# A change to a kernel

A Trainium2 kernel in raw Bass. Each change is traced through the code before it is run; then its result is given, and at the end why.

## The kernel

This version passes the check below. Parts that the changes do not touch are left out, as marked.

~~~python
from contextlib import ExitStack
import concourse.bass as bass
from concourse import mybir
P = 128
ALU = mybir.AluOpType
ACT = mybir.ActivationFunctionType
AX = mybir.AxisListType
# ... lines 8 to 13 stand in the diff
    if isinstance(value, int) and value <= 0:
        return
    eng.wait_ge(semaphore, value)
def at_least_apart(eng, semaphore, value, passed):
    at_least(eng, semaphore, value)
    if not isinstance(value, int):
        eng.sem_inc(passed, 1)
class Chain:
    def __init__(self, eng, semaphore, per_step=0):
        self.eng, self.semaphore, self.per_step = eng, semaphore, per_step
        self.base, self.n = 0, 0
    def start(self, step):
        self.base, self.n = step * self.per_step, 0
    def inc(self, ins):
        self.n += 1
        ins.then_inc(self.semaphore, 1)
    def wait(self):
        at_least(self.eng, self.semaphore, self.base + self.n)
    def link(self, ins):
        self.inc(ins)
        self.wait()
    def end(self):
        assert self.n == self.per_step
def pipeline(eng, steps, unroll, stages):
    rounds = steps // unroll
    assert rounds * unroll == steps and rounds >= 2
    last = max(lag for lag, _ in stages)
    assert last <= unroll
    def peeled(step):
        for lag, stage in stages:
            if 0 <= step - lag < steps:
                stage((step - lag) // unroll, (step - lag) % unroll)
    for step in range(unroll):
        peeled(step)
    if rounds > 2:
        with eng.Fori(1, rounds - 1) as r:
            for slot in range(unroll):
                for lag, stage in stages:
                    back = (slot - lag) // unroll
                    stage(r + back if back else r, (slot - lag) % unroll)
    for step in range(steps - unroll, steps + last):
        peeled(step)
def gnn_kernel(nc, x, src, dst, edge_attr, W1, b1, W2, b2, W1a, b1a, g1a, be1a, W2a, b2a,
               W1b, b1b, g1b, be1b, W2b, b2b, out):
    N, C = x.shape
    E = src.shape[0]
    HID = W1a.shape[1]
    assert C == 64 and HID == 128
    J = 4
    BLK = P * J
    CO = 2048
    NCO = -(-E // CO)
    EP = NCO * CO
# ... lines 67 to 73 stand in the diff
    assert NODE_P * NI == N and NBLK % 8 == 0 and HB % 4 == 0
    FULL_CO = E // CO
    LAST_BLK = E // BLK
    TAIL = E - LAST_BLK * BLK
    assert LAST_BLK == NBLK - 1 and TAIL % J == 0 and TAIL > 0
# ... lines 79 to 89 stand in the diff
    recv_table = dram("recv_table", (NP, C))
    send_table = dram("send_table", (NP, C))
    recv_edges = dram("recv_edges", (EP, C))
    max_edges = dram("max_edges", (EP, C))
    norm_table = dram("norm_table", (NP, C))
    hid_edges = dram("hid_edges", (NBLK // 2, P, 2 * BLK))
    sum_edges = dram("sum_edges", (EP, HID))
    stack = ExitStack()
    with stack:
        def tensor(scope, name, shape, dt=F32):
            return scope.enter_context(nc.sbuf_tensor(name, shape, dt))
        def banks(scope, name, shape, dt=F32):
            return scope.enter_context(nc.psum_tensor(name, shape, dt))
        def sem(name):
            phase_sems.append(nc.alloc_semaphore(name))
            return phase_sems[-1]
# ... lines 106 to 110 left out
        nodes = tensor(stack, "nodes", [P, NI, C])
        norm_deg = tensor(stack, "norm_deg", [P, NI, C + 1])
        src_cols = tensor(stack, "src_cols", [P, NBLK, J], I32)
        ident = tensor(stack, "ident", [P, P])
# ... lines 115 to 118 left out
        mids = tensor(stack, "mids", [P, 2], I32)
        sel2 = tensor(stack, "sel2", [2, P], BF16)
        def norm_step(chain, k, stats, small, var_made, dev_made, made, result):
# ... lines 122 to 125 left out
            chain.wait()
            total, gap, var, dev, mean, inv, square, both = (small[:, q, :] for q in range(8))
            chain.inc(nc.vector.tensor_tensor(total, stats[:, :, 1], stats[:, :, 4], ALU.add))
            chain.inc(nc.vector.tensor_tensor(gap, stats[:, :, 1], stats[:, :, 4], ALU.subtract))
            chain.link(nc.vector.tensor_tensor(both, stats[:, :, 2], stats[:, :, 5], ALU.add))
            chain.inc(nc.vector.scalar_tensor_tensor(out=square, in0=gap, scalar=0.25, in1=gap, op0=ALU.mult, op1=ALU.mult))
            chain.link(nc.vector.tensor_scalar(both, both, 1.0 / C, EPS, ALU.mult, ALU.add))
            nc.vector.tensor_tensor(var, both, square, ALU.add).then_inc(var_made, 1)
            chain.inc(nc.vector.tensor_scalar(mean, total, 0.5, None, ALU.mult))
            at_least(dve, dev_made, k + 1)
            chain.link(nc.vector.reciprocal(inv, dev))
            chain.end()
            for i in range(NB):
                nc.vector.tensor_scalar(result(i), nodes[:, bass.ds(k * NB + i, 1), :].rearrange("p a c -> p (a c)"),
                                        mean[:, i:i + 1], inv[:, i:i + 1], ALU.subtract, ALU.mult).then_inc(made, 1)
        NORM_LINKS = NB + 7
        def affine_of_norm(chain, root_ready, root_made, stats, sums, gain, shift, g, be):
            chain.link(nc.vector.bn_aggr(sums[:, 0:2], stats))
            nc.vector.tensor_scalar(sums[:, 2:3], sums[:, 1:2], EPS, None, ALU.add).then_inc(root_ready, 1)
            chain.eng.wait_ge(root_made, 1)
            chain.link(nc.vector.reciprocal(sums[:, 4:5], sums[:, 3:4]))
            chain.link(nc.vector.tensor_tensor(gain, g, sums[:, 4:5], ALU.mult))
            chain.link(nc.vector.tensor_tensor(sums[:, 5:6], sums[:, 0:1], gain, ALU.mult))
# ... lines 149 to 177 stand in the diff
            second = tensor(s1, "second", [P, NI])
            mids_f = tensor(s1, "mids_f", [P, 2])
            start_idx = tensor(s1, "start_idx", [P, NI], I32)
            mid_row = tensor(s1, "mid_row", [P, C])
            e_const = tensor(s1, "e_const", [1, P])
            w_ab = tensor(s1, "w_ab", [P, 2 * C])
            b1_all = tensor(s1, "b1_all", [P, C])
            recv_sb = tensor(s1, "recv_sb", [P, NI, C])
            send_sb = tensor(s1, "send_sb", [P, NI, C])
            stats = tensor(s1, "stats", [P, NB, 6])
            small = tensor(s1, "small", [P, 8, NB])
            normed = tensor(s1, "normed", [P, 2, NB, C])
            normed_t = tensor(s1, "normed_t", [P, 2, NB // 2, P])
# ... lines 191 to 209 stand in the diff
            var_made, dev_made, normed_made, normed_turned, normed_copied, ab_made = (
# ... lines 211 to 274 stand in the diff
                pool.wait_ge(consts, 3)
                nc.gpsimd.affine_select(out=ident[:, :], in_=ident[:, :], compare_op=ALU.not_equal, fill=1.0, base=0,
                                        pattern=[[-1, P]], channel_multiplier=1).then_inc(consts, 1)
                nc.gpsimd.affine_select(out=sel2[:, :], in_=sel2[:, :], compare_op=ALU.is_ge, fill=0.0, base=0,
                                        pattern=[[1, P]], channel_multiplier=-C).then_inc(consts, 1)
# ... lines 280 to 301 stand in the diff
                                            bounds_check=EP - 1, oob_is_err=False).then_inc(scattered, 16)
                pool.wait_ge(tables_out, 32)
                pool.wait_ge(mid_in, 16)
                pool.indirect_dma_start(out=mid_row[:, :], out_offset=None, in_=recv_table,
                                        in_offset=bass.IndirectOffsetOnAxis(ap=mids[:, 1:2], axis=0)).then_inc(mid_gathered, 16)
# ... lines 307 to 316 stand in the diff
                    at_least(pe, normed_made, NB * (k + 1))
                    at_least(pe, normed_copied, k)
                    for q in range(NB // 2):
                        mm = nc.tensor.transpose(ps_t[:, q, :], normed[:, s, 2 * q:2 * q + 2, :].rearrange("p a c -> p (a c)"), ident[:, :])
                    mm.then_inc(normed_turned, 1)
                def product(r, s):
                    k = r * 2 + s
                    at_least(pe, normed_copied, k + 1)
                    at_least(pe, recv_made, k)
                    at_least(pe, send_made, k)
                    for i in range(NB):
                        h = (i % 2) * C
                        mm = nc.tensor.matmul(ps_ab[:, i % 2, i // 2, :], normed_t[h:h + C, s, i // 2, :], w_ab[h:h + C, :], start=True, stop=True)
                    mm.then_inc(ab_made, 1)
                pipeline(pe, NSTEP, 2, [(0, turn), (1, product)])
                for g in range(4):
                    rows = min(P, NBLK - g * P)
                    pe.wait_ge(src_f_made, g + 1)
                    at_least(pe, src_made, g)
                    for j in range(J):
                        mm = nc.tensor.transpose(ps_src[:, j, 0:rows], src_rows_f[0:rows, g, j::J], ident[0:rows, 0:rows])
# ... lines 338 to 343 stand in the diff
                def copy_turned(r, s):
                    k = r * 2 + s
                    at_least(act, normed_turned, k + 1)
                    at_least(act, ab_made, k - 1)
                    nc.scalar.activation(normed_t[:, s, :, :], ps_t[:, 0:NB // 2, :], ACT.Relu).then_inc(normed_copied, 1)
                def copy_send(r, s):
                    at_least(act, ab_made, r * 2 + s + 1)
# ... lines 351 to 421 stand in the diff
                    norm_step(norm_chain, k, stats, small, var_made, dev_made, normed_made, lambda i: normed[:, s, i, :])
                def add_bias(r, s):
                    k = r * 2 + s
                    at_least(dve, send_made, k + 1)
# ... lines 426 to 432 stand in the diff
                        once.link(nc.vector.tensor_tensor(second[:, :], second[:, :], add[:, :], ALU.add))
                    once.link(nc.vector.scalar_tensor_tensor(out=result[:, :], in0=edges, scalar=2.0, in1=second[:, :],
                                                             op0=ALU.mult, op1=ALU.add))
                dve.wait_ge(start_made, NSTEP + 1)
                once.inc(nc.vector.tensor_copy(start2[:, 0:NI], start_f[:, :]))
                dve.wait_ge(starts_in, 16)
                once.wait()
                once.link(nc.vector.tensor_tensor(degree[:, :], start2[:, 1:NI + 1], start2[:, 0:NI], ALU.subtract))
                once.link(nc.vector.tensor_scalar(has_edge[:, :], degree[:, :], 0.5, None, ALU.is_gt))
                once.link(nc.vector.tensor_scalar(skip[:, :], has_edge[:, :], -OUT_OF_RANGE, OUT_OF_RANGE, ALU.mult, ALU.add))
                to_row(skip, start2[:, 0:NI], skip)
                nc.vector.tensor_copy(start_idx[:, :], skip[:, :]).then_inc(idx_made, 1)
                nc.vector.tensor_copy(norm_deg[:, :, C], degree[:, :])
                once.link(nc.vector.tensor_scalar(last_edge[:, :], start2[:, 1:NI + 1], -1.0, 0.0, ALU.add, ALU.max))
# ... lines 447 to 449 left out
                dve.wait_ge(mid_in, 16)
                once.link(nc.vector.tensor_copy(mids_f[:, :], mids[:, :]))
                once.link(nc.vector.tensor_scalar(spans[:, :], node_f[:, :], mids_f[:, 0:1], None, ALU.is_equal))
# ... lines 453 to 455 left out
                dve.wait_ge(src_in, 16 * 5)
                for g in range(4):
                    nc.vector.tensor_copy(src_rows_f[:, g, :], src_rows[:, g, :]).then_inc(src_f_made, 1)
                for g in range(4):
                    rows = min(P, NBLK - g * P)
                    dve.wait_ge(src_turned, g + 1)
                    nc.vector.tensor_copy(src_cols[:, g * P:g * P + rows, :],
                                          ps_src[:, :, 0:rows].rearrange("p j b -> p b j")).then_inc(src_made, 1)
        end_phase()
        with ExitStack() as s2:
# ... lines 466 to 490 left out
            pool_passed, dve_passed = sem("pool_passed2"), sem("dve_passed2")
            block = s2.enter_context(nc.Block())
            @block.sync
            def _(sp):
# ... lines 495 to 500 left out
                def load(r, s):
                    k = r * U + s
                    at_least(sp, recv_turned, k - U + 1)
                    sp.dma_start(recv_in[:, s, :, :].rearrange("p j c -> p (j c)"), recv_v[:, bass.ds(k, 1), :].rearrange("p a f -> p (a f)")).then_inc(loaded[s], 16)
                    at_least(sp, mask_spread, k - U + 1)
                    sp.dma_start(mask_in[:, s, :], mask_v[:, bass.ds(k, 1), :].rearrange("t a c -> t (a c)")).then_inc(loaded[s], 16)
                def store(r, s):
                    k = r * U + s
                    at_least(sp, rows_made, k + 1)
                    sp.dma_start(max_v[:, bass.ds(k, 1), :].rearrange("p a f -> p (a f)"), max_rows[:, s, :]).then_inc(stored[s], 16)
# ... lines 511 to 514 left out
            def _(pool):
                cols = src_cols[:, :, :].rearrange("p (t k) j -> p t (k j)", t=2)
                nc.gpsimd.memset(w2_twice[:, :], 0.0).then_inc(w2_clear, 1)
                def gather(r, s):
                    k = r * U + s
                    if s % 2 == 0:
                        at_least(pool, gathered[s], 16 * 2 * J * r)
                        at_least(pool, gathered[s + 1], 16 * 2 * J * r)
                        nc.gpsimd.tensor_copy(send_idx[:, s // 2, :, :], cols[:, :, bass.ds(k * J, 2 * J)]).then_inc(idx_copied, 1)
                        at_least(pool, idx_copied, r * (U // 2) + s // 2 + 1)
                    at_least_apart(pool, send_turned, k - U + 1, pool_passed)
                    for t in range(2):
                        for j in range(J):
                            col = (s % 2) * J + j
                            pool.indirect_dma_start(out=send_in[:, s, j, t, :], out_offset=None, in_=send_table,
                                                    in_offset=bass.IndirectOffsetOnAxis(ap=send_idx[:, s // 2, t, col:col + 1], axis=0)
# ... lines 531 to 533 left out
            def _(pe):
# ... lines 535 to 539 left out
                def turn_back(r, s):
# ... lines 541 to 543 left out
                    for j in range(J):
                        mm = nc.tensor.transpose(ps_back[s % 2][:, j, :], maxima[:, s % 2, j::J], ident[:, :])
                    mm.then_inc(back_turned, 1)
                def turn_in(r, s):
# ... lines 548 to 550 left out
                    for j in range(J):
                        mm = nc.tensor.transpose(ps_recv[s % 2][:, j::J], recv_in[:, s, j, :], ident[:, :])
                    mm.then_inc(recv_turned, 1)
# ... lines 554 to 557 left out
                    for j in range(J):
                        mm = nc.tensor.transpose(ps_send[s % 2][:, j::J], send_in[:, s, j, :, :].rearrange("p t c -> p (t c)"), ident[:, :])
                    mm.then_inc(send_turned, 1)
# ... lines 561 to 581 left out
            def _(dve):
                nc.vector.memset(filled[:, 1, BLK - 1:BLK], -BIG).then_inc(fill_start, 1)
                nc.vector.memset(maxima[:, 1, BLK - 1:BLK], -BIG).then_inc(fill_start, 1)
                dve.wait_ge(fill_start, 2)
                def maximum(r, s):
# ... lines 587 to 590 left out
                    nc.vector.tensor_tensor_scan(maxima[:, s % 2, :], mask[:, s % 2, :], ps_msg[:, :],
                                                 maxima[:, 1 - s % 2, BLK - 1:BLK], ALU.min, ALU.max).then_inc(max_done, 1)
                def fill(r, s):
                    k = r * U + s
                    at_least(dve, recv_turned, k + 1)
                    at_least(dve, mask_copied, k + 1)
                    at_least(dve, fill_done, k)
                    nc.vector.tensor_tensor_scan(filled[:, s % 2, :], mask[:, s % 2, :], ps_recv[s % 2][:, :],
                                                 filled[:, 1 - s % 2, BLK - 1:BLK], ALU.min, ALU.max).then_inc(fill_done, 1)
                def join(r, s):
# ... lines 601 to 604 left out
                    nc.vector.tensor_tensor(joined[:, s % 2, :], filled[:, s % 2, :], ps_send[s % 2][:, :], ALU.add).then_inc(join_done, 1)
                pipeline(dve, HB, U, [(1, maximum), (0, fill), (0, join)])
        end_phase()
        with ExitStack() as s3:
# ... lines 609 to 619 left out
            idx_copied, mid_in, max_used, var_made, dev_made, normed_made, relu_made, kept = (
                sem(n) for n in ("idx_copied3", "mid_in3", "max_used", "var_made3", "dev_made3", "normed_made3", "relu_made3", "kept"))
            pool_passed, dve_passed = sem("pool_passed3"), sem("dve_passed3")
            block = s3.enter_context(nc.Block())
            @block.sync
            def _(sp):
                table_v = norm_table.rearrange("(p i) c -> p i c", i=NI)
                sp.dma_start(mid_max[:, :], max_edges[2 * (MID - 1):2 * MID - 1, :].rearrange("a c -> (a c)").partition_broadcast(P)).then_inc(mid_in, 16)
                sp.dma_start(b2_all[:, :], b2.partition_broadcast(P)).then_inc(mid_in, 16)
                def store(r, s):
                    k = r * 2 + s
                    at_least(sp, relu_made, k + 1)
                    sp.dma_start(table_v[:, bass.ds(k * NB, NB), :], table_rows[:, s, :, :]).then_inc(table_out[s], 16)
                pipeline(sp, NSTEP, 2, [(0, store)])
                for s in range(2):
                    sp.wait_ge(table_out[s], 16 * (NSTEP // 2))
            @block.gpsimd
            def _(pool):
                def gather(r, s):
                    k = r * 2 + s
                    at_least(pool, max_got[s], 16 * NB * r)
                    nc.gpsimd.tensor_copy(node_idx[:, s, :], end_row[:, bass.ds(k * NB, NB)]).then_inc(idx_copied, 1)
                    at_least(pool, idx_copied, k + 1)
                    at_least_apart(pool, max_used, k - 1, pool_passed)
                    for i in range(NB):
                        pool.indirect_dma_start(out=max_in[:, s, i, :], out_offset=None, in_=max_edges,
                                                in_offset=bass.IndirectOffsetOnAxis(ap=node_idx[:, s, i:i + 1], axis=0)).then_inc(max_got[s], 16)
                pipeline(pool, NSTEP, 2, [(0, gather)])
            @block.scalar
            def _(act):
                def step(r, s):
# ... lines 651 to 656 left out
                    nc.scalar.activation(norm_deg[:, bass.ds(k * NB, NB), 0:C], normed[:, s, :, :], ACT.Relu).then_inc(kept, 1)
                pipeline(act, NSTEP, 2, [(0, step)])
            @block.vector
            def _(dve):
                dve.wait_ge(mid_in, 32)
                join_chain = Chain(dve, sem("join_chain"), 4)
                norm_chain = Chain(dve, sem("norm_chain3"), NORM_LINKS)
# ... lines 664 to 682 left out
        keep = stack.enter_context(ExitStack())
        gain = tensor(keep, "gain", [P, 2])
        shift = tensor(keep, "shift", [P, 2])
        with ExitStack() as s4:
# ... lines 687 to 701 left out
            idx_copied, w_in, turned, copied, multiplied, hid_made, stats_made, root_ready, root_made = (
                sem(n + "4") for n in ("idx_copied", "w_in", "turned", "copied", "multiplied", "hid_made", "stats_made", "root_ready", "root_made"))
            edge_copied = sem("edge_copied")
            pool_passed, dve_passed = sem("pool_passed4"), sem("dve_passed4")
            block = s4.enter_context(nc.Block())
            @block.sync
            def _(sp):
                attr_v = edge_attr[0:LAST_BLK * BLK, :].rearrange("(k p j) c -> p k (j c)", p=P, j=J)
                hid_v = hid_edges.rearrange("k p c -> p k c")
                sp.dma_start(w1a[:, :], W1a).then_inc(w_in, 16)
                with nc.allow_non_contiguous_dma(reason="one element per partition"):
                    for n, v in enumerate((b1a, g1a, be1a)):
                        sp.dma_start(vec[:, n:n + 1], v.rearrange("(p a) -> p a", a=1)).then_inc(w_in, 16)
                def load(r, s):
                    k = r * U + s
                    at_least(sp, edge_copied, k - U + 1)
                    if isinstance(k, int) and k == LAST_BLK:
                        sp.dma_start(edge_in[0:TAIL // J, s, :, :].rearrange("p j c -> p (j c)"), edge_attr[LAST_BLK * BLK:E, :].rearrange("(p j) c -> p (j c)", j=J)).then_inc(loaded[s], 16)
                    else:
                        sp.dma_start(edge_in[:, s, :, :].rearrange("p j c -> p (j c)"), attr_v[:, bass.ds(k, 1), :].rearrange("p a f -> p (a f)")).then_inc(loaded[s], 16)
# ... lines 722 to 728 left out
                for q in range(U // 2):
                    sp.wait_ge(stored[q], 16 * (NBLK // U))
            @block.gpsimd
            def _(pool):
                cols = src_cols[:, :, :].rearrange("p k j -> p (k j)")
                H = U // 2
                def gather(r, s):
                    k = r * U + s
                    if s % H == 0:
                        for q in range(s, s + H):
                            at_least(pool, gathered[q], 16 * J * r)
                        nc.gpsimd.tensor_copy(send_idx[:, s // H, :], cols[:, bass.ds(k * J, H * J)]).then_inc(idx_copied, 1)
                        at_least(pool, idx_copied, r * 2 + s // H + 1)
                    at_least_apart(pool, turned, k - U + 1, pool_passed)
                    for j in range(J):
                        col = (s % H) * J + j
                        pool.indirect_dma_start(out=pairs[:, s, j, 0:C], out_offset=None, in_=norm_table,
                                                in_offset=bass.IndirectOffsetOnAxis(ap=send_idx[:, s // H, col:col + 1], axis=0)
# ... lines 747 to 749 left out
            def _(pe):
                def turn(r, s):
# ... lines 752 to 755 left out
                    for j in range(J):
                        mm = nc.tensor.transpose(ps_pairs[s % 2][:, j::J], pairs[:, s, j, :], ident[:, :])
                    mm.then_inc(turned, 1)
# ... lines 759 to 763 left out
                pe.wait_ge(w_in, 64)
# ... lines 765 to 781 left out
            def _(dve):
                def finish(r, s):
# ... lines 784 to 787 left out
                    nc.vector.tensor_scalar(part, ps_hid[s % 2][:, :], vec[:, 0:1], None, ALU.add).then_inc(hid_made, 1)
# ... lines 789 to 797 left out
        with ExitStack() as s5:
            U = 8
            R = 4
            STEP = 2 * BLK
            JS = STEP // P
# ... lines 803 to 808 left out
            rows = tensor(s5, "rows5", [P, R, JS * HID])
# ... lines 810 to 835 left out
            def _(pe):
                def spread(r, s):
# ... lines 838 to 840 left out
                    for a in range(0, STEP, BLK):
                        mm = nc.tensor.matmul(ps_mask[s % 2][:, a:a + BLK], ones5[:, :], mask_in[:, s, a:a + BLK], start=True, stop=True)
                    mm.then_inc(mask_spread, 1)
                def turn_back(r, s):
# ... lines 845 to 847 left out
                    for j in range(JS):
                        mm = nc.tensor.transpose(ps_back[s % 2][:, j * P:(j + 1) * P], total[:, s % 2, j::JS], ident[:, :])
# ... lines 850 to 880 left out
        with ExitStack() as s6:
# ... lines 882 to 918 left out
            pool_passed, dve_passed = sem("pool_passed6"), sem("dve_passed6")
# ... lines 920 to 941 left out
            def _(pool):
                nc.gpsimd.memset(w1b_top[:, :], 0.0).then_inc(cleared, 1)
                nc.gpsimd.memset(b2a_col[:, :], 0.0).then_inc(cleared, 1)
                def gather(r, s):
# ... lines 946 to 950 left out
                    for i in range(NC):
                        pool.indirect_dma_start(out=sum_in[:, s, i, :], out_offset=None, in_=sum_edges,
                                                in_offset=bass.IndirectOffsetOnAxis(ap=node_idx[:, s, i:i + 1], axis=0)).then_inc(sum_got[s], 16)
                pipeline(pool, STEPS, 2, [(0, gather)])
            @block.tensor
            def _(pe):
# ... lines 957 to 962 left out
                def turn(r, s):
# ... lines 964 to 970 left out
                    for i in range(NC):
                        mm = nc.tensor.transpose(ps_norm[0:C + 1, i, :], norm_in[:, s, i, :], ident[:, :])
                    mm.then_inc(both_turned, 1)
                def product(r, s):
# ... lines 975 to 978 left out
                    for a, b in ((0, 512), (512, NC * P)):
                        nc.tensor.matmul(ps_hid[:, a:b], w_sum[:, :], sum_t[:, s, a:b], start=True, stop=False)
                        mm = nc.tensor.matmul(ps_hid[:, a:b], w_norm[:, :], norm_t[:, s, a:b], start=False, stop=True)
# ... lines 982 to 1057 left out
_OUTS = [((12500, 64), "float32")]
# ... lines 1059 to 1074 left out
    got = tuple(r.results[0][f"out_{i}_dram"] for i in range(len(_OUTS)))
    return got[0]
~~~

## The check

Each version is built for the chip and then run in the instruction-level simulator with its race detector on. The run must end, and the outputs must be finite and agree with the reference within bounds. A version can fail by a data race, a semaphore race, a deadlock, NaN or inf, wrong values, a read of memory that it has not written, or a refusal by the build. The simulator fills memory that was never written with NaN and refuses most reads of bytes that still belong to an earlier tile.

## Change 1, to the kernel above

~~~diff
--- before.py
+++ after.py
@@ -8,6 +8,7 @@
 F32 = mybir.dt.float32
 BF16 = mybir.dt.bfloat16
 I32 = mybir.dt.int32
+I16 = mybir.dt.int16
 BIG = 1.0e38
 EPS = 1e-5
 def at_least(eng, semaphore, value):
@@ -67,7 +68,9 @@
     NBLK = EP // BLK
     HB = NBLK // 2
     MID = HB * BLK
-    FINE = 32
+    GRP = BLK
+    NGRP = EP // GRP
+    PAD_DST = 2 ** 15 - 1
     NI = 100
     NODE_P = N // NI
     NP = P * NI
@@ -79,11 +82,10 @@
     NB = 10
     NSTEP = NI // NB
     OUT_OF_RANGE = 1.0e6
-    assert 3 * P < NBLK <= 4 * P
+    assert 3 * P < NBLK <= 4 * P and N < PAD_DST and NGRP <= 512
     def dram(name, shape, dt=F32):
         return nc.dram_tensor(name, shape, dt, kind="Internal").ap()
-    fine_rows = dram("fine_rows", (EP // FINE, FINE))
-    fine_first = dram("fine_first", (NCO, CO // FINE))
+    dst_groups = dram("dst_groups", (NGRP, GRP), I16)
     same_max = dram("same_max", (EP,), BF16)
     same_sum = dram("same_sum", (EP,), BF16)
     starts = dram("starts", (NP + P,))
@@ -149,29 +151,26 @@
             chain.link(nc.vector.tensor_tensor(shift, be, sums[:, 5:6], ALU.subtract))
         with ExitStack() as s1:
             edge_dst = tensor(s1, "edge_dst", [NCO, CO], I32)
-            edge_dst_f = tensor(s1, "edge_dst_f", [NCO, CO])
+            edge_dst16 = tensor(s1, "edge_dst16", [NCO, CO], I16)
             prev_last = tensor(s1, "prev_last", [NCO, 1], I32)
             prev_last_f = tensor(s1, "prev_last_f", [NCO, 1])
             m01 = tensor(s1, "m01", [NCO, CO], BF16)
             mbig = tensor(s1, "mbig", [NCO, CO], BF16)
-            firsts = tensor(s1, "firsts", [NCO, CO // FINE])
-            co_row = tensor(s1, "co_row", [1, NCO])
-            co_all = tensor(s1, "co_all", [P, NCO])
+            firsts = tensor(s1, "firsts", [NCO, CO // GRP])
+            first_row = tensor(s1, "first_row", [1, NGRP])
+            first_all = tensor(s1, "first_all", [P, NGRP])
             ones_row = tensor(s1, "ones_row", [1, P])
             node_i = tensor(s1, "node_i", [P, NI], I32)
             node_f = tensor(s1, "node_f", [P, NI])
             src_rows = tensor(s1, "src_rows", [P, 4, BLK], I32)
             src_rows_f = tensor(s1, "src_rows_f", [P, 4, BLK])
             floor_tile = tensor(s1, "floor_tile", [P, CO])
-            cmp = tensor(s1, "cmp", [P, NB, NCO])
-            count = tensor(s1, "count", [P, 2, NB])
-            inner = tensor(s1, "inner", [P, NB])
-            coarse_f = tensor(s1, "coarse_f", [P, NI])
-            idx_b = tensor(s1, "idx_b", [P, 2, NB], I32)
-            idx_c = tensor(s1, "idx_c", [P, 2, NB], I32)
-            rows_b = tensor(s1, "rows_b", [P, 2, NB, CO // FINE])
-            rows_c = tensor(s1, "rows_c", [P, 2, NB, FINE])
-            fine_f = tensor(s1, "fine_f", [P, NI])
+            smaller = tensor(s1, "smaller", [P, NB, GRP], BF16)
+            group_count = tensor(s1, "group_count", [P, NB])
+            count = tensor(s1, "count", [P, NB])
+            group_f = tensor(s1, "group_f", [P, NI])
+            group_idx = tensor(s1, "group_idx", [P, 2, NB], I32)
+            entries = tensor(s1, "entries", [P, 2, NB, GRP], I16)
             start_f = tensor(s1, "start_f", [P, NI])
             start2 = tensor(s1, "start2", [P, NI + 1])
             degree, skip, last_edge, spans = (tensor(s1, n, [P, NI]) for n in ("degree", "skip", "last_edge", "spans"))
@@ -191,19 +190,18 @@
             ps_t = banks(s1, "ps_t", [P, 8, P])
             ps_ab = banks(s1, "ps_ab", [P, 2, 8, P])
             ps_src = banks(s1, "ps_src", [P, J, P])
-            ps_co = banks(s1, "ps_co", [P, 512])
+            ps_first = banks(s1, "ps_first", [P, 512])
             consts = sem("consts")
-            cleared = sem("cleared")
             dst_in, src_in, x_in, w_in, mid_in = (sem(n) for n in ("dst_in", "src_in", "x_in", "w_in", "mid_in"))
             masks_made, masks_out = sem("masks_made"), sem("masks_out")
-            dst_f_made, fine_out = sem("dst_f_made"), sem("fine_out")
-            co_turned, co_copied, co_spread, co_ready = (sem(n) for n in ("co_turned", "co_copied", "co_spread", "co_ready"))
+            dst16_made, groups_out = sem("dst16_made"), sem("groups_out")
+            firsts_made, firsts_turned, row_made, firsts_spread = (
+                sem(n) for n in ("firsts_made", "firsts_turned", "row_made", "firsts_spread"))
             src_f_made, src_turned, src_made = (sem(n) for n in ("src_f_made", "src_turned", "src_made"))
-            coarse_done, rows_b_in, fine_done, rows_c_in = (sem("coarse_done"), [sem(f"rows_b_in{i}") for i in range(2)],
-                                                            sem("fine_done"), [sem(f"rows_c_in{i}") for i in range(2)])
+            group_found, entries_in = sem("group_found"), [sem(f"entries_in{i}") for i in range(2)]
             start_made = sem("start_made")
             starts_out, starts_in = sem("starts_out"), sem("starts_in")
-            floor_made, floor_out = sem("floor_made"), sem("floor_out")
+            floor_made, floor_out = sem("floor_made"), [sem(f"floor_out{i}") for i in range(2)]
             idx_made = sem("idx_made")
             scattered, mid_gathered, mid_out = sem("scattered"), sem("mid_gathered"), sem("mid_out")
             w_made = sem("w_made")
@@ -211,64 +209,41 @@
                 sem(n) for n in ("var_made", "dev_made", "normed_made", "normed_turned", "normed_copied", "ab_made"))
             recv_made, send_made, tables_out = sem("recv_made"), sem("send_made"), sem("tables_out")
             pool_passed, dve_passed = sem("pool_passed1"), sem("dve_passed1")
+            FILLS = EP * C // (P * CO)
+            dst_padded, nodes_padded, src_padded = sem("dst_padded"), sem("nodes_padded"), sem("src_padded")
             block = s1.enter_context(nc.Block())
             @block.sync
             def _(sp):
                 dst_v = dst[0:FULL_CO * CO].rearrange("(p c) -> p c", c=CO)
                 cut = FULL_CO // 16 * 16
-                sp.wait_ge(cleared, 4)
+                sp.wait_ge(dst_padded, 2)
                 sp.dma_start(edge_dst[0:cut, :], dst_v[0:cut, :]).then_inc(dst_in, 16)
                 sp.dma_start(edge_dst[cut:FULL_CO, :], dst_v[cut:FULL_CO, :]).then_inc(dst_in, 16)
                 sp.dma_start(edge_dst[FULL_CO:NCO, 0:E - FULL_CO * CO],
                              dst[FULL_CO * CO:E].rearrange("(p c) -> p c", p=1)).then_inc(dst_in, 16)
-                with nc.allow_non_contiguous_dma(reason="one element per coarse group"):
+                with nc.allow_non_contiguous_dma(reason="one element per partition"):
                     sp.dma_start(prev_last[1:NCO, :], dst_v[:, CO - 1:CO]).then_inc(dst_in, 16)
-                sp.dma_start(mids[:, :], dst[MID - 1:MID + 1].partition_broadcast(P)).then_inc(mid_in, 16)
-                for g in range(4):
-                    rows = min(P, LAST_BLK - g * P)
-                    sp.dma_start(src_rows[0:rows, g, :],
-                                 src[g * P * BLK:(g * P + rows) * BLK].rearrange("(p c) -> p c", c=BLK)).then_inc(src_in, 16)
-                sp.dma_start(src_rows[LAST_BLK - 3 * P:NBLK - 3 * P, 3, 0:TAIL],
-                             src[LAST_BLK * BLK:E].rearrange("(p c) -> p c", p=1)).then_inc(src_in, 16)
-                x_v = x.rearrange("(p i) c -> p i c", i=NI)
-                sp.dma_start(nodes[0:112, :, :], x_v[0:112, :, :]).then_inc(x_in, 16)
-                sp.dma_start(nodes[112:NODE_P, :, :], x_v[112:NODE_P, :, :]).then_inc(x_in, 16)
-                for h in range(2):
-                    sp.dma_start(w_ab[h * C:(h + 1) * C, 0:C], W1[0:C, :]).then_inc(w_in, 16)
-                    sp.dma_start(w_ab[h * C:(h + 1) * C, C:2 * C], W1[C:2 * C, :]).then_inc(w_in, 16)
-                sp.dma_start(b1_all[:, :], b1.partition_broadcast(P)).then_inc(w_in, 16)
+                sp.wait_ge(dst16_made, 1)
+                sp.dma_start(dst_groups.rearrange("(p g) f -> p (g f)", p=NCO), edge_dst16[:, :]).then_inc(groups_out, 16)
                 sp.wait_ge(floor_made, 1)
-                piece = P * CO
                 floor_v = recv_edges.rearrange("(n p r) c -> p n (r c)", p=P, r=CO // C)
-                per = EP * C // piece // 4
-                for q in range(4):
-                    sp.dma_start(floor_v[:, q * per:(q + 1) * per, :],
-                                 floor_tile[:, :].unsqueeze(1).broadcast_to([P, per, CO])).then_inc(floor_out, 16)
-                sp.wait_ge(dst_f_made, 2)
-                sp.dma_start(fine_rows.rearrange("(p g) f -> p (g f)", p=NCO), edge_dst_f[:, :]).then_inc(fine_out, 16)
-                sp.dma_start(fine_first, firsts[:, :]).then_inc(fine_out, 16)
+                def fill(r, s):
+                    at_least(sp, floor_out[s], 16 * r)
+                    sp.dma_start(floor_v[:, bass.ds(r * 2 + s, 1), :].rearrange("p n c -> p (n c)"), floor_tile[:, :]).then_inc(floor_out[s], 16)
+                pipeline(sp, FILLS, 2, [(0, fill)])
                 sp.wait_ge(masks_made, 2)
                 sp.dma_start(same_sum.rearrange("(p c) -> p c", c=CO), m01[:, :]).then_inc(masks_out, 16)
                 sp.dma_start(same_max.rearrange("(p c) -> p c", c=CO), mbig[:, :]).then_inc(masks_out, 16)
-                sp.wait_ge(recv_made, NSTEP)
-                sp.dma_start(recv_table.rearrange("(p i) c -> p (i c)", i=NI), recv_sb[:, :, :].rearrange("p i c -> p (i c)")).then_inc(tables_out, 16)
-                sp.wait_ge(send_made, NSTEP)
-                sp.dma_start(send_table.rearrange("(p i) c -> p (i c)", i=NI), send_sb[:, :, :].rearrange("p i c -> p (i c)")).then_inc(tables_out, 16)
-                sp.wait_ge(start_made, NSTEP + 1)
-                sp.dma_start(starts[0:NP].rearrange("(p i) -> p i", i=NI), start_f[:, :]).then_inc(starts_out, 16)
-                sp.dma_start(starts[NP:NP + P].rearrange("(p i) -> p i", p=1), e_const[:, :]).then_inc(starts_out, 16)
-                sp.wait_ge(starts_out, 32)
-                with nc.allow_non_contiguous_dma(reason="one element per partition"):
-                    sp.dma_start(start2[:, NI:NI + 1], starts[NI:NI + NP].rearrange("(p i) -> p i", i=NI)[:, 0:1]).then_inc(starts_in, 16)
                 sp.wait_ge(mid_gathered, 16)
                 sp.wait_ge(scattered, 16 * NI)
                 sp.dma_start(recv_edges[1:2, :], mid_row[0:1, :]).then_inc(mid_out, 16)
                 sp.wait_ge(mid_out, 16)
                 sp.wait_ge(masks_out, 32)
-                sp.wait_ge(tables_out, 32)
             @block.gpsimd
             def _(pool):
-                nc.gpsimd.memset(floor_tile[:, :], -BIG).then_inc(floor_made, 1)
+                nc.gpsimd.memset(nodes[96:P, :, :], 0.0).then_inc(nodes_padded, 1)
+                pool.wait_ge(nodes_padded, 1)
+                nc.gpsimd.memset(src_rows[:, 3, :], 0).then_inc(src_padded, 1)
                 nc.gpsimd.memset(ident[:, :], 0.0).then_inc(consts, 1)
                 nc.gpsimd.memset(sel2[:, :], 1.0).then_inc(consts, 1)
                 nc.gpsimd.iota(node_i[:, :], [[1, NI]], base=0, channel_multiplier=NI).then_inc(consts, 1)
@@ -280,22 +255,18 @@
                 pool.wait_ge(consts, 5)
                 nc.gpsimd.affine_select(out=sel2[:, :], in_=sel2[:, :], compare_op=ALU.is_ge, fill=0.0, base=C - 1,
                                         pattern=[[-1, P]], channel_multiplier=C).then_inc(consts, 1)
-                pool.wait_ge(fine_out, 32)
-                def fetch(table, width, ready, idx, rows, got):
-                    def stage(r, s):
-                        at_least_apart(pool, ready, r * 2 + s + 1, pool_passed)
-                        for i in range(NB):
-                            pool.indirect_dma_start(out=rows[:, s, i, :], out_offset=None, in_=table,
-                                                    in_offset=bass.IndirectOffsetOnAxis(ap=idx[:, s, i:i + 1], axis=0)
-                                                    ).then_inc(got[s], 16)
-                    return stage
-                pipeline(pool, NSTEP, 2, [
-                    (0, fetch(fine_first, CO // FINE, coarse_done, idx_b, rows_b, rows_b_in)),
-                    (1, fetch(fine_rows, FINE, fine_done, idx_c, rows_c, rows_c_in)),
-                ])
+                pool.wait_ge(groups_out, 16)
+                def fetch(r, s):
+                    at_least_apart(pool, group_found, r * 2 + s + 1, pool_passed)
+                    for i in range(NB):
+                        pool.indirect_dma_start(out=entries[:, s, i, :], out_offset=None, in_=dst_groups,
+                                                in_offset=bass.IndirectOffsetOnAxis(ap=group_idx[:, s, i:i + 1], axis=0)
+                                                ).then_inc(entries_in[s], 16)
+                pipeline(pool, NSTEP, 2, [(0, fetch)])
                 pool.wait_ge(idx_made, 1)
                 pool.wait_ge(recv_made, NSTEP)
-                pool.wait_ge(floor_out, 64)
+                for s in range(2):
+                    pool.wait_ge(floor_out[s], 16 * (FILLS // 2))
                 for i in range(NI):
                     pool.indirect_dma_start(out=recv_edges, out_offset=bass.IndirectOffsetOnAxis(ap=start_idx[:, i:i + 1], axis=0),
                                             in_=recv_sb[:, i, :], in_offset=None,
@@ -307,10 +278,12 @@
             @block.tensor
             def _(pe):
                 pe.wait_ge(consts, 4)
-                pe.wait_ge(dst_f_made, 2)
-                nc.tensor.transpose(ps_co[0:1, 0:NCO], firsts[:, 0:1], ident[0:NCO, 0:NCO]).then_inc(co_turned, 1)
-                pe.wait_ge(co_copied, 2)
-                nc.tensor.matmul(ps_co[:, 256:256 + NCO], ones_row[:, :], co_row[:, :], start=True, stop=True).then_inc(co_spread, 1)
+                pe.wait_ge(firsts_made, 1)
+                for g in range(CO // GRP):
+                    mm = nc.tensor.transpose(ps_first[0:1, g * NCO:(g + 1) * NCO], firsts[:, g:g + 1], ident[0:NCO, 0:NCO])
+                mm.then_inc(firsts_turned, 1)
+                pe.wait_ge(row_made, 2)
+                nc.tensor.matmul(ps_first[:, 0:NGRP], ones_row[:, :], first_row[:, :], start=True, stop=True).then_inc(firsts_spread, 1)
                 pe.wait_ge(w_made, 1)
                 def turn(r, s):
                     k = r * 2 + s
@@ -338,6 +311,22 @@
                     mm.then_inc(src_turned, 1)
             @block.scalar
             def _(act):
+                act.dma_start(mids[:, :], dst[MID - 1:MID + 1].partition_broadcast(P)).then_inc(mid_in, 16)
+                for h in range(2):
+                    act.dma_start(w_ab[h * C:(h + 1) * C, 0:C], W1[0:C, :]).then_inc(w_in, 16)
+                    act.dma_start(w_ab[h * C:(h + 1) * C, C:2 * C], W1[C:2 * C, :]).then_inc(w_in, 16)
+                act.dma_start(b1_all[:, :], b1.partition_broadcast(P)).then_inc(w_in, 16)
+                act.wait_ge(nodes_padded, 1)
+                x_v = x.rearrange("(p i) c -> p i c", i=NI)
+                act.dma_start(nodes[0:112, :, :], x_v[0:112, :, :]).then_inc(x_in, 16)
+                act.dma_start(nodes[112:NODE_P, :, :], x_v[112:NODE_P, :, :]).then_inc(x_in, 16)
+                act.wait_ge(src_padded, 1)
+                for g in range(4):
+                    rows = min(P, LAST_BLK - g * P)
+                    act.dma_start(src_rows[0:rows, g, :],
+                                  src[g * P * BLK:(g * P + rows) * BLK].rearrange("(p c) -> p c", c=BLK)).then_inc(src_in, 16)
+                act.dma_start(src_rows[LAST_BLK - 3 * P:NBLK - 3 * P, 3, 0:TAIL],
+                              src[LAST_BLK * BLK:E].rearrange("(p c) -> p c", p=1)).then_inc(src_in, 16)
                 def deviation(r, s):
                     at_least(act, var_made, r * 2 + s + 1)
                     nc.scalar.activation(small[:, 3, :], small[:, 2, :], ACT.Sqrt).then_inc(dev_made, 1)
@@ -351,71 +340,68 @@
                     nc.scalar.copy(send_sb[:, bass.ds((r * 2 + s) * NB, NB), :].rearrange("p (q h) c -> p q h c", h=2),
                                    ps_ab[:, :, 0:NB // 2, C:2 * C].rearrange("p h q c -> p q h c")).then_inc(send_made, 1)
                 pipeline(act, NSTEP, 2, [(0, deviation), (0, copy_turned), (1, copy_send)])
+                act.wait_ge(recv_made, NSTEP)
+                act.dma_start(recv_table.rearrange("(p i) c -> p (i c)", i=NI), recv_sb[:, :, :].rearrange("p i c -> p (i c)")).then_inc(tables_out, 16)
+                act.wait_ge(send_made, NSTEP)
+                act.dma_start(send_table.rearrange("(p i) c -> p (i c)", i=NI), send_sb[:, :, :].rearrange("p i c -> p (i c)")).then_inc(tables_out, 16)
+                act.wait_ge(start_made, NSTEP + 1)
+                act.dma_start(starts[0:NP].rearrange("(p i) -> p i", i=NI), start_f[:, :]).then_inc(starts_out, 16)
+                act.dma_start(starts[NP:NP + P].rearrange("(p i) -> p i", p=1), e_const[:, :]).then_inc(starts_out, 16)
+                act.wait_ge(starts_out, 32)
+                with nc.allow_non_contiguous_dma(reason="one element per partition"):
+                    act.dma_start(start2[:, NI:NI + 1], starts[NI:NI + NP].rearrange("(p i) -> p i", i=NI)[:, 0:1]).then_inc(starts_in, 16)
+                act.wait_ge(tables_out, 32)
             @block.vector
             def _(dve):
                 once = Chain(dve, sem("dve_once"))
-                nc.vector.memset(prev_last[:, :], -1).then_inc(cleared, 1)
-                nc.vector.memset(edge_dst[96:NCO, :], 1000000).then_inc(cleared, 1)
-                nc.vector.memset(nodes[96:P, :, :], 0.0).then_inc(cleared, 1)
-                nc.vector.memset(src_rows[:, 3, :], 0).then_inc(cleared, 1)
-                nc.vector.memset(ones_row[:, :], 1.0).then_inc(co_copied, 1)
+                nc.vector.memset(prev_last[:, :], -1).then_inc(dst_padded, 1)
+                nc.vector.memset(edge_dst[96:NCO, E - FULL_CO * CO:CO], PAD_DST).then_inc(dst_padded, 1)
+                nc.vector.memset(floor_tile[:, :], -BIG).then_inc(floor_made, 1)
+                nc.vector.memset(ones_row[:, :], 1.0).then_inc(row_made, 1)
                 nc.vector.memset(e_const[:, :], float(E)).then_inc(start_made, 1)
                 dve.wait_ge(dst_in, 64)
-                nc.vector.tensor_copy(edge_dst_f[:, :], edge_dst[:, :]).then_inc(dst_f_made, 1)
-                dve.wait_ge(dst_f_made, 1)
-                nc.vector.tensor_copy(firsts[:, :], edge_dst_f[:, ::FINE]).then_inc(dst_f_made, 1)
-                once.inc(nc.vector.tensor_copy(prev_last_f[:, :], prev_last[:, :]))
-                once.link(nc.vector.tensor_tensor(m01[:, 1:CO], edge_dst_f[:, 1:CO], edge_dst_f[:, 0:CO - 1], ALU.is_equal))
-                nc.vector.tensor_tensor(m01[:, 0:1], edge_dst_f[:, 0:1], prev_last_f[:, :], ALU.is_equal).then_inc(masks_made, 1)
-                dve.wait_ge(co_turned, 1)
-                nc.vector.tensor_copy(co_row[:, :], ps_co[0:1, 0:NCO]).then_inc(co_copied, 1)
-                dve.wait_ge(masks_made, 1)
-                nc.vector.tensor_scalar(mbig[:, :], m01[:, :], 2 * BIG, -BIG, ALU.mult, ALU.add).then_inc(masks_made, 1)
-                dve.wait_ge(co_spread, 1)
-                once.inc(nc.vector.tensor_copy(co_all[:, :], ps_co[:, 256:256 + NCO]))
+                nc.vector.tensor_copy(firsts[:, :], edge_dst[:, ::GRP]).then_inc(firsts_made, 1)
+                nc.vector.tensor_copy(edge_dst16[:, :], edge_dst[:, :]).then_inc(dst16_made, 1)
+                once.link(nc.vector.tensor_copy(prev_last_f[:, :], prev_last[:, :]))
+                dve.wait_ge(firsts_turned, 1)
+                nc.vector.tensor_copy(first_row[:, :].rearrange("a (p g) -> a p g", p=NCO),
+                                      ps_first[0:1, 0:NGRP].rearrange("a (g p) -> a p g", p=NCO)).then_inc(row_made, 1)
+                dve.wait_ge(dst16_made, 1)
+                once.link(nc.vector.tensor_tensor(m01[:, 1:CO], edge_dst16[:, 1:CO], edge_dst16[:, 0:CO - 1], ALU.is_equal))
+                nc.vector.tensor_tensor(m01[:, 0:1], edge_dst16[:, 0:1], prev_last_f[:, :], ALU.is_equal).then_inc(masks_made, 1)
+                dve.wait_ge(firsts_spread, 1)
+                once.inc(nc.vector.tensor_copy(first_all[:, :], ps_first[:, 0:NGRP]))
                 dve.wait_ge(consts, 3)
                 once.link(nc.vector.tensor_copy(node_f[:, :], node_i[:, :]))
                 dve.wait_ge(w_in, 16 * 5)
                 nc.vector.tensor_tensor(w_ab[:, 0:C], w_ab[:, 0:C], w_ab[:, C:2 * C], ALU.subtract).then_inc(w_made, 1)
                 dve.wait_ge(x_in, 32)
-                coarse_chain = Chain(dve, sem("coarse_chain"), 3)
-                fine_chain = Chain(dve, sem("fine_chain"), 4)
-                edge_chain = Chain(dve, sem("edge_chain"), 2)
+                group_chain = Chain(dve, sem("group_chain"), NB + 1)
+                entry_chain = Chain(dve, sem("entry_chain"), NB)
                 norm_chain = Chain(dve, sem("norm_chain"), NORM_LINKS)
-                def count_smaller(chain, k, s, rows, width):
-                    target = node_f[:, bass.ds(k * NB, NB)].unsqueeze(2).broadcast_to([P, NB, width])
-                    chain.link(nc.vector.tensor_tensor(cmp[:, :, 0:width], rows, target, ALU.is_lt))
-                    chain.link(nc.vector.tensor_reduce(count[:, s, :], cmp[:, :, 0:width], AX.X, ALU.add))
-                def coarse(r, s):
-                    k = r * 2 + s
-                    coarse_chain.start(k)
-                    count_smaller(coarse_chain, k, s, co_all[:, :].unsqueeze(1).broadcast_to([P, NB, NCO]), NCO)
-                    keep = coarse_f[:, bass.ds(k * NB, NB)]
-                    coarse_chain.link(nc.vector.tensor_scalar(keep, count[:, s, :], -1.0, 0.0, ALU.add, ALU.max))
-                    coarse_chain.end()
-                    at_least(dve, rows_b_in[s], 16 * NB * r)
-                    nc.vector.tensor_scalar(idx_b[:, s, :], keep, 0.0, None, ALU.add).then_inc(coarse_done, 1)
-                def fine(r, s):
-                    k = r * 2 + s
-                    at_least(dve, rows_b_in[s], 16 * NB * (r + 1))
-                    fine_chain.start(k)
-                    count_smaller(fine_chain, k, s, rows_b[:, s, :, :], CO // FINE)
-                    fine_chain.link(nc.vector.tensor_scalar(inner[:, :], count[:, s, :], -1.0, 0.0, ALU.add, ALU.max))
-                    keep = fine_f[:, bass.ds(k * NB, NB)]
-                    fine_chain.link(nc.vector.scalar_tensor_tensor(
-                        out=keep, in0=coarse_f[:, bass.ds(k * NB, NB)], scalar=float(CO // FINE), in1=inner[:, :],
-                        op0=ALU.mult, op1=ALU.add))
-                    fine_chain.end()
-                    at_least(dve, rows_c_in[s], 16 * NB * r)
-                    nc.vector.tensor_scalar(idx_c[:, s, :], keep, 0.0, None, ALU.add).then_inc(fine_done, 1)
-                def edge(r, s):
-                    k = r * 2 + s
-                    at_least(dve, rows_c_in[s], 16 * NB * (r + 1))
-                    edge_chain.start(k)
-                    count_smaller(edge_chain, k, s, rows_c[:, s, :, :], FINE)
-                    edge_chain.end()
-                    nc.vector.scalar_tensor_tensor(out=start_f[:, bass.ds(k * NB, NB)], in0=fine_f[:, bass.ds(k * NB, NB)],
-                                                   scalar=float(FINE), in1=count[:, s, :], op0=ALU.mult, op1=ALU.add).then_inc(start_made, 1)
+                def count_smaller(chain, k, counts, row_of, width):
+                    for i in range(NB):
+                        chain.inc(nc.vector.tensor_scalar(smaller[:, i, 0:width], row_of(i), node_f[:, bass.ds(k * NB + i, 1)], 0.0,
+                                                          ALU.is_lt, ALU.add, accum_out=counts[:, i:i + 1]))
+                    chain.wait()
+                def find_group(r, s):
+                    k = r * 2 + s
+                    group_chain.start(k)
+                    count_smaller(group_chain, k, group_count, lambda i: first_all[:, :], NGRP)
+                    keep = group_f[:, bass.ds(k * NB, NB)]
+                    group_chain.link(nc.vector.tensor_scalar(keep, group_count[:, :], -1.0, 0.0, ALU.add, ALU.max))
+                    group_chain.end()
+                    at_least(dve, entries_in[s], 16 * NB * r)
+                    nc.vector.tensor_scalar(group_idx[:, s, :], keep, 0.0, None, ALU.add).then_inc(group_found, 1)
+                def find_start(r, s):
+                    k = r * 2 + s
+                    at_least(dve, entries_in[s], 16 * NB * (r + 1))
+                    at_least(dve, start_made, k + 1)
+                    entry_chain.start(k)
+                    count_smaller(entry_chain, k, count, lambda i: entries[:, s, i, :], GRP)
+                    entry_chain.end()
+                    nc.vector.scalar_tensor_tensor(out=start_f[:, bass.ds(k * NB, NB)], in0=group_f[:, bass.ds(k * NB, NB)],
+                                                   scalar=float(GRP), in1=count[:, :], op0=ALU.mult, op1=ALU.add).then_inc(start_made, 1)
                 def norm(r, s):
                     k = r * 2 + s
                     at_least_apart(dve, normed_turned, k - 1, dve_passed)
@@ -426,7 +412,9 @@
                     nc.vector.tensor_tensor(recv_sb[:, bass.ds(k * NB, NB), :].rearrange("p (q h) c -> p q h c", h=2),
                                             ps_ab[:, :, 0:NB // 2, 0:C].rearrange("p h q c -> p q h c"),
                                             b1_all[:, :].unsqueeze(1).unsqueeze(1).broadcast_to([P, NB // 2, 2, C]), ALU.add).then_inc(recv_made, 1)
-                pipeline(dve, NSTEP, 2, [(0, coarse), (0, norm), (1, fine), (2, edge), (1, add_bias)])
+                pipeline(dve, NSTEP, 2, [(0, find_group), (0, norm), (1, add_bias), (1, find_start)])
+                dve.wait_ge(masks_made, 1)
+                nc.vector.tensor_scalar(mbig[:, :], m01[:, :], 2 * BIG, -BIG, ALU.mult, ALU.add).then_inc(masks_made, 1)
                 def to_row(result, edges, add):
                     once.link(nc.vector.tensor_scalar(second[:, :], edges, MID - 0.5, float(1 - 2 * MID), ALU.is_gt, ALU.mult))
                     if add is not None:
~~~

### Trace

1. Hunks in order.
- Adds `I16`; `FINE` gives way to `GRP = 512`, `NGRP`, `PAD_DST = 32767`.
- DRAM `dst_groups` (NGRP, 512) I16 replaces `fine_rows`, `fine_first`.
- SBUF: `edge_dst16`, `firsts` [NCO, 4], `first_row`, `first_all`, `smaller` BF16, `group_count`, `count`, `group_f`, `group_idx`, `entries` I16.
- PSUM `ps_first`; semaphores `dst16_made`, `groups_out`, `firsts_*`, `row_made`, `group_found`, `entries_in`, `floor_out[2]`, three `*_padded`; `FILLS`.
- Sync: loads `dst`, stores `dst_groups`, fills `recv_edges` in a loop, stores masks.
- Pool: takes two memsets, one-level `fetch`, waits on `floor_out[s]`.
- PE: four transposes and one matmul into `ps_first`.
- Act: takes the input loads and the table and `starts` DMAs.
- DVE: new padding, `count_smaller` with `accum_out`, `find_group`, `find_start`, `mbig` moved after the pipeline.

2. Sizes. NBLK = 4·NCO, `NBLK % 8 == 0`, 384 < NBLK ≤ 512, so NCO is even, 98 to 128. E is not printed; `LAST_BLK == NBLK - 1` gives E − FULL_CO·CO = 1536 + TAIL and FULL_CO = NCO − 1. Taking NCO = 98: NGRP = 392, FILLS = EP·64/(128·2048) = NCO/2 = 49. Does `pipeline(sp, FILLS, 2, ...)` break its assert? `HB % 4 == 0` gives only 2·NCO % 4 == 0, so NCO even and FILLS may be odd. The passing code had `per = EP * C // piece // 4` over four DMAs covering `floor_v`; a full fill needs FILLS % 4 == 0, so NCO is a multiple of 8 if the old fill was complete. With NCO = 98 the old code would fill 48 of 49 pieces, with 100 it would fill 48 of 50, leaving never-written rows that phase 2 loads into a scan. A passing base points to NCO in {104, 112, 120, 128}. The trace continues with NCO = 104: FILLS = 52, rounds = 26, NGRP = 416. E itself is left out.

3. `fill`: slot s, round r waits `floor_out[s] >= 16*r`, so one DMA is in flight per semaphore. r runs 0 to 25, pieces 0 to 51. Pool waits 16·26 = 416 on each, the full count. `floor_made` comes from the DVE memset before `sp.wait_ge(floor_made, 1)`. Scatter follows the fill.

4. `edge_dst` padding. The memset covers rows 96 to 103, columns from 1536 + TAIL on. Rows below FULL_CO are loaded whole after `sp.wait_ge(dst_padded, 2)`; row 103 is loaded up to that column. Every byte has a writer. 32767 fits I16 and exceeds N = 12500. DVE reads after `dst_in` 64, four DMAs.

5. Waits lost with `cleared`. `nodes[96:P]`: Pool memset, `act.wait_ge(nodes_padded, 1)`, then loads. `src_rows[:, 3, :]`: `src_padded`, waited on Act before the loads; DVE reads after `src_in` 80. `mids`: `mid_in` 16 is still awaited by Pool and DVE. Sync drops `tables_out` 32; Act and Pool both wait for it. Nothing is left uncovered here.

6. `ps_first`, one bank. PE transposes columns g·104 to (g+1)·104 on partition 0 after `firsts_made` 1 and `consts` 4. DVE copies after `firsts_turned`; index (g p) maps to p·4 + g, the row order of `dst_groups`. `row_made` reaches 2 only with both the `ones_row` memset and that copy, so the matmul overwrites the bank after the read. `start=True` clears the bank's bits, as the Trainium skill's page "PSUM — Partial Sum Buffer" states, and 416 ≤ 512 columns. DVE reads after `firsts_spread`.

7. `edge_dst16` is read by Sync and DVE after `dst16_made` 1. `prev_last_f` is linked before the compare. `m01[:, 1:CO]` is linked, then column 0 increments `masks_made`; `mbig` waits for 1, Sync for 2. Is the late `mbig` a cycle? Sync stalls at `masks_made` 2, after it has issued `dst_groups` and all fills, which are all Pool needs from it. No cycle.

8. DVE order. Step 0: group(0), norm(0). Step 1: group(1), norm(1), bias(0), start(0). Step k: group(k), norm(k), bias(k−1), start(k−1). Step 10: bias(9), start(9).
- `group_idx[:, s]` rewritten at k = 2: waits `entries_in[0]` ≥ 160, all gathers of k = 0 done.
- `entries[:, 0]` refilled by fetch(2) after `group_found` 3. group(2) follows start(0), whose `entry_chain.wait()` at 10 completed the reads.
- start(k) waits `entries_in[s]` ≥ 160·(r+1): k = 9 gives 800, five fetches. Only one fetch per slot is in flight.
- `count` rewritten in start(1): `start_made` ≥ 2 means the `e_const` memset plus start(0)'s final op. Closed by that wait.
- `group_count` rewritten in group(k+1): the reader was linked.
- `smaller` is shared by both chains. Every use ends in `chain.wait()` before the next begins, and rows i differ within a use.
- Chain counts: group 10 + 1 = 11, entry 10, matching `per_step`.

9. Could `start_made` ≥ k+1 be met by different increments? The memset and all later increments come from DVE, each later one behind the wait for its predecessor: start(0) waits 1, which only the memset can give. Act waits 11, the total.

10. Operands. `tensor_scalar` with `accum_out` takes an fp32 or I16 input, an fp32 pointer scalar, BF16 0/1 output and an fp32 accumulator. The Trainium skill's page "VectorE: DVE Perf Modes" names this form and says it runs as a main instruction plus an accumulator read. Counts reach 512; the accumulator destination is fp32 and compute is fp32, so they are exact, and integer operands convert exactly below 2^24. Whether `ALU.add` with 0.0 is the reduce operation and whether the builder's low-precision check looks at the BF16 `smaller`, the Trainium skill does not say. The scalar `node_f[:, bass.ds(k*NB+i, 1)]` has a register offset inside `Fori`; it stays within 0 to 99. All DMAs keep their dtype; the I16 gather rows are 1024 bytes.

11. Values. group = max(count of firsts < node − 1, 0); start = 512·group + entries below node. With sorted `dst`, the next group's first is ≥ node, so the sum is the lower bound. Nodes 12500 to 12799 select the last group, whose first (column 1536) is real since TAIL > 0; padding is not counted, so start = E.

12. Act tail. `recv_made` 10, `send_made` 10 and `start_made` 11 all arise inside the DVE pipeline, before DVE waits `starts_in`. bias(k) needs `send_made` k+1, issued by Act in step k+1 after copy_turned(k+1), which needs norm(k+1); DVE runs norm(k+1) before bias(k). Registers in the Act loop are unchanged. No deadlock.

13. Space, bytes per partition. Added: `edge_dst16` 4096, `smaller` 10240, `entries` 20480, `first_row` and `first_all` 3328, about 38.1 K. Removed: `edge_dst_f` 8192, `cmp` 4160, `rows_b` 5120, `rows_c` 2560, about 1.5 K small. Known total: nodes 25600, norm_deg 26000, src_cols 6656, edge_dst 8192, masks 8192, src_rows pair 16384, floor 8192, tables 51200, normed pair 10240, new 38144, small about 8000: about 206,800 plus unprinted lines 115 to 118. The Trainium skill's page "SBUF — State Buffer" gives about 208 KiB, 212,992. The margin is near 6 KB; the total cannot be completed.

14. Weighing. No race, cycle or unwritten read follows from the printed lines. The riskiest new access is the refill of `entries[:, s]`, closed by `entry_chain.wait()` ahead of `group_found`. Open risks are build refusals: space, parity of FILLS, the `accum_out` form. The forecast is a pass.

Verdict before the run: it passes the check (chance of passing: 62 in 100).

### Result

The version passed the check.

## Why change 1 passed

A near version failed with a data race:

~~~text
RaceCondition: Serialization hazard (Pool instruction with Q7 core 6 writing SBUF partitions 96-111 then Pool instruction with Q7 core 0 writing SBUF partitions 96-111): the earlier instruction is Pool instruction #5 and engine Pool is only synchronized with Pool instructions through #4 when the current instruction issues; two Q7 cores both reading, or both writing, the same 16 SBUF partitions at the same time can corrupt data and hang the Pool engine (seen on trn2 hardware). Make the Pool engine wait for the earlier instruction's completion before it issues the current one.
Earlier instruction:
[cut]
~~~

From that version to this one:

~~~diff
--- before.py
+++ after.py
@@ -242,6 +242,7 @@
             @block.gpsimd
             def _(pool):
+                nc.gpsimd.memset(nodes[96:P, :, :], 0.0).then_inc(nodes_padded, 1)
+                pool.wait_ge(nodes_padded, 1)
                 nc.gpsimd.memset(src_rows[:, 3, :], 0).then_inc(src_padded, 1)
-                nc.gpsimd.memset(nodes[96:P, :, :], 0.0).then_inc(nodes_padded, 1)
                 nc.gpsimd.memset(ident[:, :], 0.0).then_inc(consts, 1)
                 nc.gpsimd.memset(sel2[:, :], 1.0).then_inc(consts, 1)
@@ -396,4 +397,5 @@
                     k = r * 2 + s
                     at_least(dve, entries_in[s], 16 * NB * (r + 1))
+                    at_least(dve, start_made, k + 1)
                     entry_chain.start(k)
                     count_smaller(entry_chain, k, count, lambda i: entries[:, s, i, :], GRP)
~~~

The weak place is the head of the Pool stream, where the change moved two memsets from VectorE. In a Pool compute instruction the Q7 cores are counted from the operand's start partition. `memset(nodes[96:P, :, :], 0.0)` therefore puts core 0 on partitions 96-111, while `memset(src_rows[:, 3, :], 0)` starts at partition 0 and puts core 6 there.

The rule comes from the message: two cores writing the same 16 partitions at the same time can corrupt data and hang Pool, so Pool must wait for the earlier instruction's completion. The Trainium skill's page "GPSIMD Engine Reference" adds that consecutive Pool instructions are no barrier between cores.

The near version ran the `src_rows` memset, then the `nodes` memset, with no wait. The message's order, core 6 then core 0 on 96-111, fits that pair; it names only Pool instruction #5, and the `src_rows` memset is the only printed Pool instruction of that block ahead of the `nodes` memset.

Here the `nodes` memset goes first and `pool.wait_ge(nodes_padded, 1)` holds Pool until it completes. The memsets, `iota` and `affine_select` that follow all start at partition 0, so each partition stays with one core. The swap without the wait would leave core 0 then core 6 unordered (not run). The second hunk, `at_least(dve, start_made, k + 1)`, is a VectorE wait and does not bear on this message. In the original kernel both memsets ran on `nc.vector`, which uses no Q7 core.

On a chip. No chip run of this version is shown, and a pass in the simulator leaves that open.

The trace in hindsight. The trace missed the risk that the near run shows. Step 5 checked the Act waits on both memsets but never their Pool neighbours or `pool.wait_ge(nodes_padded, 1)`; step 14 ranked the `entries[:, s]` refill first. Steps 3 to 9 carried the forecast, and their counts hold.

Step 12 is false in "`start_made` 11 all arise inside the DVE pipeline": 10 do, and 1 comes from the `e_const` memset before it. The same sentence is false for `send_made`: its 10 increments come from `nc.scalar.copy` in the Act pipeline.

Step 2 guessed NCO = 104, as E is not printed; steps 3, 4, 6 and 13 rest on it. Step 13 also lacked left-out lines. The pass settles space, the `accum_out` form at build, and an even `FILLS`, so NCO is a multiple of 4.

To carry over. When compute instructions such as memsets move onto Pool, compare the start partitions of neighbouring Pool instructions. Where they differ and both write the same partitions, even in different tensors, look for a Pool wait on the earlier one's completion semaphore.
